# A change to a kernel

A Trainium2 kernel in raw Bass. Each change is traced through the code before it is run; then its result is given, and at the end why.

## The inputs

The reference program's inputs, by name, type and shape:

~~~text
x: float32 [10000, 128]
adj: float32 [10000, 10000]
L0_gnn_item_feat: float32 [10000, 128]
L0_gnn_W_item: float32 [128, 128]
L0_gnn_b_item: float32 [128]
L0_gnn_W_user: float32 [128, 128]
L0_gnn_b_user: float32 [128]
L0_ffn_Wg: float32 [128, 8]
L0_ffn_bg: float32 [8]
L0_ffn_bias: float32 [8]
L0_ffn_W1: float32 [8, 128, 256]
L0_ffn_b1: float32 [8, 256]
L0_ffn_W2: float32 [8, 256, 128]
L0_ffn_b2: float32 [8, 128]
~~~

## The kernel

This version passes the check below. Parts that the changes do not touch are left out, as marked.

~~~python
from contextlib import ExitStack
import concourse.bass as bass
from concourse import mybir
F32 = mybir.dt.float32
F32R = mybir.dt.float32r
U32 = mybir.dt.uint32
ALU = mybir.AluOpType
ACT = mybir.ActivationFunctionType
P = 128
N = 10000
D = 128
E = 8
H = 256
HC = E * H // P
BLOCK = 512
FULL = N // BLOCK
LAST = N - FULL * BLOCK
BLOCKS = FULL + 1
Q = 4
assert LAST > 0 and BLOCK == Q * P and LAST % (2 * Q) == 0
TILES = -(-N // P)
CHUNKS = [3] * 23 + [2] * 5
CH = len(CHUNKS)
FIRST = [sum(CHUNKS[:c]) for c in range(CH + 1)]
RING = 4
AHEAD_HI, AHEAD_LO = 3, 2
assert sum(CHUNKS) == TILES and CH % RING == 0
GROUPS = -(-TILES // 4)
HR = 4
ITEMS = HR - 1
H_AHEAD = 3
QUARTER = HC * P // 4
EPS = 1e-5
TURN_X1, TURN_LN, GATE, TURN_C, TURN_X, USER = 5, 13, 19, 28, 60, 70
LAYER1 = [30 + round(4.08 * k) for k in range(HC)]
LAYER2 = [s + 9 for s in LAYER1]
RESULT = LAYER2[-1] - TILES
W1_AT = 8
LOAD_X, LOAD_XT = 12, 23
assert LAYER1[-1] - TILES < TURN_LN and RESULT + 1 < LAYER2[0] and LAYER1[-1] < 2 * TILES
C_ID, C_WU, C_WG, C_B1, C_BU, C_IOTA, C_END = 0, 128, 256, 264, 280, 281, 313
S_WI, S_B2, S_BG, S_BIAS, S_END = 0, 128, 256, 288, 320
def chunk_of(slot):
    return next(c for c in range(CH) if slot < FIRST[c + 1])
def width(b):
    return LAST if isinstance(b, int) and b == BLOCKS - 1 else BLOCK
def build(nc, adjT, adjT_last, itemT, x, x_last, xT, xT_last, w1, w2, consts, item_bias, selectors, start,
          outT, outT_last):
    with ExitStack() as ctx:
        def sb(name, shape, dt=F32):
            return ctx.enter_context(nc.sbuf_tensor(name, shape, dt))
        def ps(name):
            return ctx.enter_context(nc.psum_tensor(name, [P, BLOCK], F32))
        def sem(name):
            return ctx.enter_context(nc.semaphore(name))
        raw = sb("raw", [P, RING, max(CHUNKS) * BLOCK])
        adj_hi = sb("adj_hi", [P, RING, max(CHUNKS) * BLOCK], F32R)
        adj_lo = sb("adj_lo", [P, RING, max(CHUNKS) * BLOCK], F32R)
        h_hi = sb("h_hi", [P, TILES, D], F32R)
        h_lo = sb("h_lo", [P, TILES, D], F32R)
        w1_hi = sb("w1_hi", [P, HC * P], F32R)
        w1_lo = sb("w1_lo", [P, HC * P], F32R)
        w2_sb = sb("w2_sb", [P, HC * P])
        cst = sb("cst", [P, C_END])
        gate_bias = sb("gate_bias", [P, Q, E])
        wg_hi = sb("wg_hi", [P, E], F32R)
        wg_lo = sb("wg_lo", [P, E], F32R)
        select = sb("select", [2 * E, E, P], F32R)
        b2_hi = sb("b2_hi", [2 * E, D], F32R)
        b2_lo = sb("b2_lo", [2 * E, D], F32R)
        rows = sb("rows", [P, Q, D])
        cols = sb("cols", [P, BLOCK])
        xT_sb = sb("xT_sb", [P, BLOCK])
        x1T = sb("x1T", [P, BLOCK])
        x1T_old = sb("x1T_old", [P, BLOCK])
        out_sb = sb("out_sb", [P, BLOCK])
        w1_raw = [x1T_old, out_sb, x1T, cols]
        ln_hi = sb("ln_hi", [P, BLOCK], F32R)
        ln_lo = sb("ln_lo", [P, BLOCK], F32R)
        pre = sb("pre", [P, 2, BLOCK])
# ... lines 81 to 93 left out
        egap = sb("egap", [P, Q])
        den = sb("den", [P, Q])
        wt = sb("wt", [P, 2, Q])
        hot = sb("hot", [P, 2, Q, E])
        comb = sb("comb", [P, Q, E])
        comb_hi = sb("comb_hi", [P, Q, E], F32R)
        comb_two = sb("comb_two", [P, Q, 2 * E])
        combT = sb("combT", [2 * E, BLOCK], F32R)
        ident = cst[:, C_ID:C_ID + P]
        wuT = cst[:, C_WU:C_WU + D]
        wg = cst[:, C_WG:C_WG + E]
        b1 = cst[:, C_B1:C_B1 + HC]
        b_user = cst[:, C_BU:C_BU + 1]
        iota = cst[:, C_IOTA:C_IOTA + Q * E].rearrange("p (q e) -> p q e", q=Q)
        wiT = xT_sb[:, S_WI:S_WI + D]
        b2_raw = xT_sb[0:2 * E, S_B2:S_B2 + D]
        bg = xT_sb[:, S_BG:S_BG + Q * E].rearrange("p (q e) -> p q e", q=Q)
        bias = xT_sb[:, S_BIAS:S_BIAS + Q * E].rearrange("p (q e) -> p q e", q=Q)
        item_bc = hid_sb[:, ITEMS, :]
        acc = ps("acc")
        y = ps("y")
        hid = [ps(f"hid{i}") for i in range(2)]
        wgt = [ps(f"wgt{i}") for i in range(2)]
        turn_a = ps("turn_a")
        turn_b = ps("turn_b")
        const_loaded = sem("const_loaded")
        item_loaded = [sem(f"item_loaded{i}") for i in range(ITEMS)]
        w1_loaded = sem("w1_loaded")
        w2_loaded = sem("w2_loaded")
        select_made = sem("select_made")
        small_made = sem("small_made")
        half_made = sem("half_made")
        h_made = sem("h_made")
        h_full = sem("h_full")
        h_hi_made = sem("h_hi_made")
        h_lo_made = sem("h_lo_made")
        w_hi_made = sem("w_hi_made")
        w_lo_made = sem("w_lo_made")
        raw_loaded = [sem(f"raw_loaded{i}") for i in range(RING)]
        hi_ready = sem("hi_ready")
        lo_ready = sem("lo_ready")
# ... lines 135 to 160 left out
        comb_turned = sem("comb_turned")
        combT_ready = sem("combT_ready")
# ... lines 163 to 170 left out
        ROUTER_STEPS = 11
        SMALL = 5
        CONSTS = 4
        def upto(b, age, per, i):
            return b * per + (i + 1 - age * per)
        block = ctx.enter_context(nc.Block())
        @block.sync
        def _(sp):
            def of(full, last, b):
                if isinstance(b, int) and b == BLOCKS - 1:
                    return last
                return full[bass.ds(b, 1)].rearrange("a p n -> (a p) n")
            def load_items(g):
                if g >= ITEMS:
                    sp.wait_ge(h_made, g - ITEMS + 1)
                n = min(4, TILES - 4 * g) * P
                sp.dma_start(hid_sb[:, g % ITEMS, 0:n], itemT[:, 4 * g * P:4 * g * P + n])\
                  .then_inc(item_loaded[g % ITEMS], 16)
            def load_adj(b, c):
                w = width(b)
                sp.dma_start(raw[:, c % RING, 0:CHUNKS[c] * w],
                             of(adjT, adjT_last, b)[:, FIRST[c] * w:FIRST[c + 1] * w])\
                  .then_inc(raw_loaded[c % RING], 16)
            def load_x(b):
                w = width(b)
                if not (isinstance(b, int) and b == 0):
                    sp.wait_ge(ln_turned, b)
                sp.dma_start(rows[0:w // Q, :, :].rearrange("p q d -> p (q d)"), of(x, x_last, b))\
                  .then_inc(x_loaded, 16)
            def load_xT(b):
                w = width(b)
                if isinstance(b, int) and b == 0:
                    sp.wait_ge(h_full, GROUPS)
                else:
                    sp.wait_ge(x1_ready, b)
                sp.dma_start(xT_sb[:, 0:w], of(xT, xT_last, b)).then_inc(xT_loaded, 16)
            def store(b, age):
                w = width(b - age)
                sp.wait_ge(out_ready, b - (age - 1))
                sp.dma_start(of(outT, outT_last, b - age), out_sb[:, 0:w]).then_inc(out_stored, 16)
            def iteration(b, adj, next_adj, old):
                for c in range(CH):
                    if c + RING < CH and adj:
                        sp.wait_ge(lo_ready, upto(b, 0, CH, c))
                        load_adj(b, c + RING)
                    elif c + RING >= CH and next_adj:
                        sp.wait_ge(lo_ready, upto(b, 0, CH, c))
                        load_adj(b + 1, c + RING - CH)
                    if adj and c == LOAD_X:
                        load_x(b)
                    if adj and c == LOAD_XT:
                        load_xT(b)
                    if old and c == chunk_of(RESULT) + 3:
                        store(b, 2)
                    if isinstance(b, int) and b == 0:
                        for g in range(ITEMS, GROUPS):
                            if c == chunk_of(max(4 * (g - ITEMS - H_AHEAD), 0)):
                                load_items(g)
            sp.dma_start(xT_sb[:, 0:S_END], start).then_inc(const_loaded, 16)
            sp.dma_start(cst[:, :], consts).then_inc(const_loaded, 16)
            load_items(0)
            sp.dma_start(item_bc, item_bias).then_inc(const_loaded, 16)
            sp.dma_start(pre[0:2 * E, :, :].rearrange("p a b -> p (a b)"), selectors).then_inc(const_loaded, 16)
            load_adj(0, 0)
            load_items(1)
            load_items(2)
            for c in range(1, RING):
                load_adj(0, c)
            for i in range(4):
                sp.dma_start(w1_raw[i][:, :], w1[:, i * QUARTER:(i + 1) * QUARTER]).then_inc(w1_loaded, 16)
            sp.dma_start(w2_sb[:, :], w2).then_inc(w2_loaded, 16)
            iteration(0, True, True, False)
            iteration(1, True, True, False)
            with sp.Fori(2, BLOCKS - 2) as b:
                iteration(b, True, True, True)
            iteration(BLOCKS - 2, True, True, True)
            iteration(BLOCKS - 1, True, False, True)
            store(BLOCKS, 2)
            store(BLOCKS + 1, 2)
            sp.wait_ge(out_stored, 16 * BLOCKS)
        @block.tensor
        def _(pe):
            def product(out, hi, lo, m_hi, m_lo, start, stop):
                pe.matmul(out, hi, m_hi, start=start, stop=False)
                pe.matmul(out, hi, m_lo, start=False, stop=False)
                return pe.matmul(out, lo, m_hi, start=False, stop=stop)
            def make_h(g):
                if g == 0:
                    pe.wait_ge(const_loaded, 16 * CONSTS)
                if g >= 2:
                    pe.wait_ge(h_full, g - 1)
                pe.wait_ge(item_loaded[g % ITEMS], 16 * (g // ITEMS + 1))
                for t in range(min(4, TILES - 4 * g)):
                    mm = pe.matmul(hid[g % 2][:, t * D:(t + 1) * D], hid_sb[:, g % ITEMS, t * P:(t + 1) * P], wiT,
                                   start=True, stop=True)
                mm.then_inc(h_made, 1)
            def turn(out, source, rows_in, done):
                for q in range(Q):
                    mm = pe.transpose(out(q), source(q), ident[0:rows_in, 0:rows_in])
                mm.then_inc(done, 1)
            def adj_tile(b, t):
                w = width(b)
                c = chunk_of(t)
                i = t - FIRST[c]
                if isinstance(b, int) and b == 0 and t % 4 == 0:
                    pe.wait_ge(h_hi_made, t // 4 + 1)
                    pe.wait_ge(h_lo_made, t // 4 + 1)
                if i == 0:
                    pe.wait_ge(hi_ready, upto(b, 0, CH, c))
                    pe.wait_ge(lo_ready, upto(b, 0, CH, c))
                at = slice(i * w, (i + 1) * w)
                mm = product(acc[:, 0:w], h_hi[:, t, :], h_lo[:, t, :],
                             adj_hi[:, c % RING, at], adj_lo[:, c % RING, at],
                             start=(t == 0), stop=(t == TILES - 1))
                if i == CHUNKS[c] - 1:
                    mm.then_inc(chunk_used, 1)
            def gate(b, age):
                u = width(b - age) // Q
                pe.wait_ge(ln_lo_made, upto(b, age, 1, 0))
                for q in range(Q):
                    mm = product(turn_a[0:u, q * E:(q + 1) * E], ln_hi[:, q * u:(q + 1) * u],
                                 ln_lo[:, q * u:(q + 1) * u], wg_hi[:, :], wg_lo[:, :], start=True, stop=True)
                mm.then_inc(gate_done, 1)
            def layer1(b, age, k):
                w = width(b - age)
                if k == 0:
                    pe.wait_ge(w_lo_made, 4)
                if k >= 2:
                    pe.wait_ge(pre_ready, upto(b, age, HC, k - 2))
                at = slice(k * P, (k + 1) * P)
                product(hid[k % 2][:, 0:w], w1_hi[:, at], w1_lo[:, at], ln_hi[:, 0:w], ln_lo[:, 0:w],
                        start=True, stop=True).then_inc(hid_done, 1)
            def spread_weights(b, age, e):
                w = width(b - age)
                if e == 0:
                    pe.wait_ge(combT_ready, upto(b, age, 1, 0))
                if e >= 2:
                    pe.wait_ge(hid_ready, upto(b, age, HC, 2 * e - 3))
                pe.matmul(wgt[e % 2][:, 0:w], select[:, e, :], combT[:, 0:w],
                          start=True, stop=True).then_inc(wgt_done, 1)
            def layer2(b, age, k):
                w = width(b - age)
                if k == 0:
                    if not (isinstance(b, int) and b == 1):
                        pe.wait_ge(out_ready, upto(b, 2, 1, 0))
                    pe.matmul(y[:, 0:w], b2_hi[:, :], combT[:, 0:w], start=True, stop=False)
                    pe.matmul(y[:, 0:w], b2_lo[:, :], combT[:, 0:w], start=False, stop=False)
                pe.wait_ge(hid_ready, upto(b, age, HC, k))
                pe.matmul(y[:, 0:w], w2_sb[:, k * P:(k + 1) * P], hid_sb[:, k % HR, 0:w],
                          start=False, stop=(k == HC - 1)).then_inc(hid_used, 1)
            def iteration(b, adj, prev, old):
                w = width(b)
                u = width(b - 1) // Q
                for s in range(TILES):
                    if isinstance(b, int) and b == 0 and s % 4 == 0 and s // 4 + H_AHEAD < GROUPS:
                        make_h(s // 4 + H_AHEAD)
                    if prev and s == TURN_X1:
                        pe.wait_ge(x1_ready, upto(b, 1, 1, 0))
                        turn(lambda q: turn_a[0:u, q * D:(q + 1) * D],
                             lambda q: x1T[:, q * u:(q + 1) * u], P, x1_turned)
                    if prev and s == TURN_LN:
                        pe.wait_ge(x1_normed, upto(b, 1, 1, 0))
                        turn(lambda q: turn_b[:, q * u:(q + 1) * u], lambda q: rows[0:u, q, :], u, ln_turned)
                    if prev and s == GATE:
                        gate(b, 1)
                    if prev and s == TURN_C:
                        pe.wait_ge(comb_ready, upto(b, 1, 1, 0))
                        turn(lambda q: turn_b[0:2 * E, q * u:(q + 1) * u],
                             lambda q: comb_two[0:u, q, :], u, comb_turned)
                    for age in (1, 2):
                        slot = s + (age - 1) * TILES
                        for k in range(HC):
                            if (prev, old)[age - 1] and slot == LAYER1[k]:
                                layer1(b, age, k)
                                if k % 2 == 0:
                                    spread_weights(b, age, k // 2)
                            if (prev, old)[age - 1] and slot == LAYER2[k]:
                                layer2(b, age, k)
                    if adj and s == TURN_X:
                        pe.wait_ge(x_normed, upto(b, 0, 1, 0))
                        turn(lambda q: turn_a[:, q * (w // Q):(q + 1) * (w // Q)],
                             lambda q: rows[0:w // Q, q, :], w // Q, x_turned)
                    if adj and s == USER:
                        pe.wait_ge(xcols_ready, upto(b, 0, 1, 0))
                        pe.matmul(acc[:, 0:w], wuT, cols[:, 0:w], start=False, stop=False)
                    if adj:
                        if s == 0 and prev:
                            pe.wait_ge(acc_read, upto(b, 1, 1, 0))
                        adj_tile(b, s)
                if adj:
                    pe.drain().then_inc(acc_done, 1)
            for g in range(H_AHEAD):
                make_h(g)
            iteration(0, True, False, False)
            pe.wait_ge(small_made, SMALL)
            pe.wait_ge(select_made, 1)
            pe.wait_ge(w2_loaded, 16)
            iteration(1, True, True, False)
            with pe.Fori(2, BLOCKS - 1) as b:
# ... lines 370 to 374 left out
        def _(act):
            def copy(out, in_):
                return act.activation(out, in_, ACT.Copy)
            def hi(b, c):
                act.wait_ge(raw_loaded[c % RING], b * (16 * CH // RING) + 16 * (c // RING + 1))
                if not (isinstance(b, int) and b == 0 and c < RING):
                    act.wait_ge(chunk_used, b * CH + (c - RING + 1))
                n = CHUNKS[c] * width(b)
                copy(adj_hi[:, c % RING, 0:n], raw[:, c % RING, 0:n]).then_inc(hi_ready, 1)
            def h_hi_part(g):
                n = min(4, TILES - 4 * g)
                act.wait_ge(h_full, g + 1)
                copy(h_hi[:, 4 * g:4 * g + n, :].rearrange("p t d -> p (t d)"),
                     pre[:, g % 2, 0:n * D]).then_inc(h_hi_made, 1)
            def normalise(source, i, u, done):
                for q in range(Q):
                    last = act.activation(rows[0:u, q, :], source(q), ACT.Identity,
                                          bias=shift[0:u, i, q:q + 1], scale=rstd[0:u, i, q:q + 1])
                last.then_inc(done, 1)
            def relu_hidden(b, age, k):
                w = width(b - age)
                act.wait_ge(hid_done, upto(b, age, HC, k))
                if k >= 2:
                    act.wait_ge(hid_ready, upto(b, age, HC, k - 2))
                act.activation(pre[:, k % 2, 0:w], hid[k % 2][:, 0:w], ACT.Relu,
                               bias=b1[:, k:k + 1]).then_inc(pre_ready, 1)
            def iteration(b, adj, next_adj, prev, old):
                w = width(b)
                wp = width(b - 1)
                for c in range(CH):
                    if adj and c + AHEAD_HI < CH:
                        hi(b, c + AHEAD_HI)
                    elif next_adj and c + AHEAD_HI >= CH:
                        hi(b + 1, c + AHEAD_HI - CH)
                    if isinstance(b, int) and b == 0:
                        for g in range(H_AHEAD, GROUPS):
                            if c == chunk_of(4 * (g - H_AHEAD)):
                                h_hi_part(g)
                        if W1_AT <= c < W1_AT + 4:
                            i = c - W1_AT
                            act.wait_ge(w1_loaded, 64)
                            copy(w1_hi[:, i * QUARTER:(i + 1) * QUARTER], w1_raw[i][:, :]).then_inc(w_hi_made, 1)
                    if prev and c == chunk_of(TURN_LN) - 1:
                        act.wait_ge(x1_shift, upto(b, 1, 1, 0))
                        normalise(lambda q: turn_a[0:wp // Q, q * D:(q + 1) * D], 0, wp // Q, x1_normed)
                    if prev and c == chunk_of(TURN_LN):
                        act.wait_ge(ln_turned, upto(b, 1, 1, 0))
                        copy(ln_hi[:, 0:wp], turn_b[:, 0:wp]).then_inc(ln_hi_made, 1)
                        copy(cols[:, 0:wp], turn_b[:, 0:wp]).then_inc(ln_cols, 1)
                    if prev and c == chunk_of(GATE) + 2:
                        act.wait_ge(gap_ready, upto(b, 1, 1, 0))
                        act.activation(egap[:, :], gap[:, :], ACT.Exp).then_inc(egap_ready, 1)
                    if prev and c == chunk_of(TURN_C):
                        act.wait_ge(comb_turned, upto(b, 1, 1, 0))
                        copy(combT[:, 0:wp], turn_b[0:2 * E, 0:wp]).then_inc(combT_ready, 1)
                    for age in (1, 2):
                        for k in range(HC):
                            slot = LAYER1[k] - (age - 1) * TILES
                            if (prev, old)[age - 1] and 0 <= slot < TILES and chunk_of(slot) == c:
                                relu_hidden(b, age, k)
                    if adj and c == chunk_of(TURN_X) - 2:
                        act.wait_ge(x_shift, upto(b, 0, 1, 0))
                        normalise(lambda q: rows[0:w // Q, q, :], 1, w // Q, x_normed)
                    if adj and c == chunk_of(TURN_X):
                        act.wait_ge(x_turned, upto(b, 0, 1, 0))
                        copy(cols[:, 0:w], turn_a[:, 0:w]).then_inc(xcols_ready, 1)
                if adj:
                    act.wait_ge(acc_done, upto(b, 0, 1, 0))
                    act.activation(cols[:, 0:w], acc[:, 0:w], ACT.Relu, bias=b_user).then_inc(acc_read, 1)
            act.wait_ge(const_loaded, 16 * CONSTS)
            copy(select[:, :, :].rearrange("p e m -> p (e m)"),
                 pre[0:2 * E, :, :].rearrange("p a b -> p (a b)")).then_inc(select_made, 1)
            copy(b2_hi[:, :], b2_raw).then_inc(small_made, 1)
            copy(wg_hi[:, :], wg).then_inc(small_made, 1)
            hi(0, 0)
            for g in range(H_AHEAD):
                h_hi_part(g)
            for c in range(1, AHEAD_HI):
                hi(0, c)
# ... lines 454 to 462 left out
        def _(pool):
            def root(i, steps, count, rooted):
                pool.wait_ge(steps, count)
                pool.tensor_tensor(rstd[:, i, :], var_eps[:, i, :], minus_half[:, :], ALU.pow).then_inc(rooted, 1)
            pool.memset(minus_half[:, :], -0.5).then_inc(half_made, 1)
            pool.wait_ge(half_made, 1)
            root(1, x_stats, 3, x_rstd)
            with pool.Fori(1, BLOCKS) as b:
                root(0, x1_stats, upto(b, 1, 3, 2), x1_rstd)
                root(1, x_stats, upto(b, 0, 3, 2), x_rstd)
            root(0, x1_stats, 3 * BLOCKS, x1_rstd)
        @block.vector
        def _(dve):
            def lo(b, c):
                dve.wait_ge(hi_ready, upto(b, 0, CH, c))
                n = CHUNKS[c] * width(b)
                dve.tensor_tensor(adj_lo[:, c % RING, 0:n], raw[:, c % RING, 0:n],
                                  adj_hi[:, c % RING, 0:n], ALU.subtract).then_inc(lo_ready, 1)
            def h_with_bias(g):
                n = min(4, TILES - 4 * g) * D
                dve.wait_ge(h_made, g + 1)
                if g == 0:
                    dve.wait_ge(select_made, 1)
                if g >= 2:
                    dve.wait_ge(h_lo_made, g - 1)
                dve.tensor_tensor(pre[:, g % 2, 0:n], hid[g % 2][:, 0:n], item_bc[:, 0:n], ALU.add)\
                   .then_inc(h_full, 1)
            def h_lo_part(g):
                n = min(4, TILES - 4 * g)
                dve.wait_ge(h_hi_made, g + 1)
                dve.tensor_tensor(h_lo[:, 4 * g:4 * g + n, :].rearrange("p t d -> p (t d)"),
                                  pre[:, g % 2, 0:n * D],
                                  h_hi[:, 4 * g:4 * g + n, :].rearrange("p t d -> p (t d)"),
                                  ALU.subtract).then_inc(h_lo_made, 1)
            def carry_wait():
                dve.memset(spacer[:, :], 0.0)
            def moments_of(source, i, u, b, age, steps):
                for q in range(Q):
                    last = dve.bn_stats(stats[0:u, i, q, :], source(q))
                last.then_inc(steps, 1)
                dve.wait_ge(steps, upto(b, age, 3, 0))
                carry_wait()
                for q in range(Q):
                    last = dve.bn_aggr(moments[0:u, i, q, :], stats[0:u, i, q, :])
                last.then_inc(steps, 1)
                dve.wait_ge(steps, upto(b, age, 3, 1))
                dve.tensor_scalar(var_eps[0:u, i, :], moments[0:u, i, :, 1], EPS, None, ALU.add).then_inc(steps, 1)
            def shift_of(i, u, b, age, rooted, done):
                dve.wait_ge(rooted, upto(b, age, 1, 0))
                dve.scalar_tensor_tensor(out=shift[0:u, i, :], in0=moments[0:u, i, :, 0], scalar=-1.0,
                                         in1=rstd[0:u, i, :], op0=ALU.mult, op1=ALU.mult).then_inc(done, 1)
            def wide(v):
                return v.broadcast_to([P, Q, E])
            def router_steps(b, age, step):
                def then(instruction):
                    nonlocal step
                    step += 1
                    instruction.then_inc(router, 1)
                    dve.wait_ge(router, upto(b, age, ROUTER_STEPS, step - 1))
                return then
            def route_top(b, age):
# ... lines 524 to 531 left out
                then(last)
                dve.tensor_tensor(gap[:, :], top[:, :, 1], top[:, :, 0], ALU.subtract).then_inc(gap_ready, 1)
                for q in range(Q):
                    last = dve.max_index(top_at[:, q, :], top[:, q, :], logits[:, q, :])
                then(last)
                then(dve.tensor_copy(top_f[:, :, :], top_at[:, :, 0:2]))
                for j in range(2):
                    last = dve.tensor_tensor(hot[:, j, :, :], iota, wide(top_f[:, :, j:j + 1]), ALU.is_equal)
                last.then_inc(router, 1)
            def route_weights(b, age):
                then = router_steps(b, age, 5)
# ... lines 543 to 545 left out
                then(dve.tensor_tensor(wt[:, 1, :], egap[:, :], wt[:, 0, :], ALU.mult))
                for j in range(2):
                    last = dve.tensor_tensor(hot[:, j, :, :], hot[:, j, :, :],
                                             wide(wt[:, j, :].unsqueeze(2)), ALU.mult)
                then(last)
                then(dve.tensor_tensor(comb[:, :, :], hot[:, 0, :, :], hot[:, 1, :, :], ALU.add))
                then(dve.tensor_copy(comb_hi[:, :, :], comb[:, :, :]))
                dve.tensor_copy(comb_two[:, :, 0:E], comb_hi[:, :, :].bitcast(F32))
                dve.tensor_tensor(comb_two[:, :, E:2 * E], comb[:, :, :], comb_hi[:, :, :].bitcast(F32),
                                  ALU.subtract).then_inc(comb_ready, 1)
            def weigh(b, age, k):
                w = width(b - age)
                dve.wait_ge(pre_ready, upto(b, age, HC, k))
                if k % 2 == 0:
                    dve.wait_ge(wgt_done, upto(b, age, E, k // 2))
                if k >= HR:
                    dve.wait_ge(hid_used, upto(b, age, HC, k - HR))
                dve.tensor_tensor(hid_sb[:, k % HR, 0:w], pre[:, k % 2, 0:w], wgt[k // 2 % 2][:, 0:w],
                                  ALU.mult).then_inc(hid_ready, 1)
            def result(b, age):
                w = width(b - age)
                dve.wait_ge(hid_used, upto(b, age, HC, HC - 1))
                dve.wait_ge(old_ready, upto(b, age, 1, 0))
                if not (isinstance(b, int) and b == age):
                    dve.wait_ge(out_stored, upto(b, age + 1, 16, 15))
                dve.tensor_tensor(out_sb[:, 0:w], y[:, 0:w], x1T_old[:, 0:w], ALU.add).then_inc(out_ready, 1)
            def keep_x1(b, age):
                w = width(b - age)
                if not (isinstance(b, int) and b == age):
                    dve.wait_ge(out_ready, upto(b, age + 1, 1, 0))
                dve.wait_ge(x1_ready, upto(b, age, 1, 0))
                dve.tensor_copy(x1T_old[:, 0:w], x1T[:, 0:w]).then_inc(old_ready, 1)
            def iteration(b, adj, next_adj, prev, old):
                w = width(b)
                u = width(b - 1) // Q
                for c in range(CH):
                    if adj and c + AHEAD_LO < CH:
                        lo(b, c + AHEAD_LO)
                    elif next_adj and c + AHEAD_LO >= CH:
                        lo(b + 1, c + AHEAD_LO - CH)
                    if isinstance(b, int) and b == 0:
                        for g in range(H_AHEAD, GROUPS):
                            if c == chunk_of(4 * (g - H_AHEAD)):
                                h_with_bias(g)
                                h_lo_part(g)
                        if W1_AT <= c < W1_AT + 4:
                            at = slice((c - W1_AT) * QUARTER, (c - W1_AT + 1) * QUARTER)
                            dve.wait_ge(w_hi_made, c - W1_AT + 1)
                            dve.tensor_tensor(w1_lo[:, at], w1_raw[c - W1_AT][:, :], w1_hi[:, at],
                                              ALU.subtract).then_inc(w_lo_made, 1)
                    if prev and c == chunk_of(TURN_X1):
                        dve.wait_ge(x1_turned, upto(b, 1, 1, 0))
                        moments_of(lambda q: turn_a[0:u, q * D:(q + 1) * D], 0, u, b, 1, x1_stats)
                    if prev and c == chunk_of(TURN_X1) + 1:
                        shift_of(0, u, b, 1, x1_rstd, x1_shift)
                    if prev and c == chunk_of(TURN_LN) + 1:
                        dve.wait_ge(ln_cols, upto(b, 1, 1, 0))
                        dve.tensor_tensor(ln_lo[:, 0:Q * u], cols[:, 0:Q * u], ln_hi[:, 0:Q * u], ALU.subtract)\
                           .then_inc(ln_lo_made, 1)
                    if prev and c == chunk_of(GATE) + 1:
                        route_top(b, 1)
                    if prev and c == chunk_of(GATE) + 2:
                        route_weights(b, 1)
                    for age in (1, 2):
                        for k in range(HC):
                            slot = LAYER1[k] - (age - 1) * TILES
                            if (prev, old)[age - 1] and 0 <= slot < TILES and chunk_of(slot) == c:
                                weigh(b, age, k)
                    if old and c == chunk_of(RESULT) + 1:
                        result(b, 2)
                    if prev and c == chunk_of(RESULT) + 2:
                        keep_x1(b, 1)
                    if adj and c == chunk_of(TURN_X) - 4:
                        dve.wait_ge(x_loaded, upto(b, 0, 16, 15))
                        moments_of(lambda q: rows[0:w // Q, q, :], 1, w // Q, b, 0, x_stats)
                    if adj and c == chunk_of(TURN_X) - 3:
                        shift_of(1, w // Q, b, 0, x_rstd, x_shift)
                if adj:
                    dve.wait_ge(acc_read, upto(b, 0, 1, 0))
                    if prev:
                        dve.wait_ge(old_ready, upto(b, 1, 1, 0))
                    dve.wait_ge(xT_loaded, upto(b, 0, 16, 15))
                    dve.tensor_tensor(x1T[:, 0:w], cols[:, 0:w], xT_sb[:, 0:w], ALU.add).then_inc(x1_ready, 1)
            dve.memset(var_eps[:, :, :], 1.0)
            dve.memset(logits[:, :, :], 0.0)
            dve.wait_ge(const_loaded, 16 * CONSTS)
            dve.tensor_tensor(gate_bias[:, :, :], bg, bias, ALU.add).then_inc(small_made, 1)
            for g in range(H_AHEAD):
                h_with_bias(g)
                if g == 0:
                    lo(0, 0)
                h_lo_part(g)
            dve.wait_ge(small_made, 3)
            dve.tensor_tensor(b2_lo[:, :], b2_raw, b2_hi[:, :], ALU.subtract).then_inc(small_made, 1)
            dve.tensor_tensor(wg_lo[:, :], wg, wg_hi[:, :], ALU.subtract).then_inc(small_made, 1)
            for c in range(1, AHEAD_LO):
                lo(0, c)
            iteration(0, True, True, False, False)
            iteration(1, True, True, True, False)
            iteration(2, True, True, True, True)
# ... lines 646 to 651 left out
def kernel(**inputs):
    import numpy as np
    import concourse.bacc as bacc
    from concourse.bass_utils import run_bass_kernel_spmd as run
    a = {k: np.asarray(v) for k, v in inputs.items()}
    x, adj = a["x"], a["adj"]
    f32 = np.float32
    pad = TILES * P - N
    def by_block(v, layout):
        full = [layout(v[b * BLOCK:(b + 1) * BLOCK]) for b in range(FULL)]
        return np.stack(full), layout(v[FULL * BLOCK:])
    def adj_layout(v):
        t = np.zeros((TILES * P, len(v)), f32)
        t[:N] = v.T
        return t.reshape(TILES, P, len(v)).transpose(1, 0, 2).reshape(P, TILES * len(v))
    adj_t, adj_t_last = by_block(adj, adj_layout)
    x_rows, x_rows_last = by_block(x, lambda v: v.reshape(Q, -1, D).transpose(1, 0, 2).reshape(-1, Q * D))
    x_t, x_t_last = by_block(x, lambda v: v.T)
    item_t = np.pad(a["L0_gnn_item_feat"], ((0, pad), (0, 0))).T
    consts = np.zeros((P, C_END), f32)
    consts[:, C_ID:C_ID + P] = np.eye(P, dtype=f32)
    consts[:, C_WU:C_WU + D] = a["L0_gnn_W_user"].T
    consts[:, C_WG:C_WG + E] = a["L0_ffn_Wg"]
    consts[:, C_B1:C_B1 + HC] = a["L0_ffn_b1"].reshape(HC, P).T
    consts[:, C_BU] = a["L0_gnn_b_user"]
    consts[:, C_IOTA:C_IOTA + Q * E] = np.tile(np.arange(E, dtype=f32), Q)
    start = np.zeros((P, S_END), f32)
    start[:, S_WI:S_WI + D] = a["L0_gnn_W_item"].T
    start[0:2 * E, S_B2:S_B2 + D] = np.concatenate([a["L0_ffn_b2"], a["L0_ffn_b2"]], axis=0)
    start[:, S_BG:S_BG + Q * E] = np.tile(a["L0_ffn_bg"], Q)
    start[:, S_BIAS:S_BIAS + Q * E] = np.tile(a["L0_ffn_bias"], Q)
    selectors = np.zeros((2, E, E, P), f32)
    for e in range(E):
        selectors[:, e, e, :] = 1.0
    arrays = {
        "adjT": adj_t,
        "adjT_last": adj_t_last,
        "itemT": item_t,
        "x": x_rows,
        "x_last": x_rows_last,
        "xT": x_t,
        "xT_last": x_t_last,
        "w1": a["L0_ffn_W1"].transpose(1, 0, 2).reshape(D, E * H),
        "w2": a["L0_ffn_W2"].reshape(HC, P, D).transpose(1, 0, 2).reshape(P, HC * D),
        "consts": consts,
        "item_bias": np.tile(a["L0_gnn_b_item"], (P, 4)),
        "selectors": selectors.reshape(2 * E, E * P),
        "start": start,
    }
    nc = bacc.Bacc("TRN2", target_bir_lowering=False, num_devices=1, dynamic_dma_scratch_size=1024)
    feed, args = {}, []
    for name, array in arrays.items():
        feed[name + "_dram"] = np.ascontiguousarray(array)
        args.append(nc.dram_tensor(name + "_dram", array.shape, F32, kind="ExternalInput").ap())
    for name, shape in (("outT_dram", (FULL, D, BLOCK)), ("outT_last_dram", (D, LAST))):
        args.append(nc.dram_tensor(name, shape, F32, kind="ExternalOutput").ap())
# ... lines 708 to 713 left out
~~~

## The check

Each version is built for the chip and then run in the instruction-level simulator with its race detector on. The run must end, and the outputs must be finite and agree with the reference within bounds. A version can fail by a data race, a semaphore race, a deadlock, NaN or inf, wrong values, a read of memory that it has not written, or a refusal by the build. The simulator fills memory that was never written with NaN and refuses most reads of bytes that still belong to an earlier tile.

## Change 1, to the kernel above

~~~diff
--- before.py
+++ after.py
@@ -31,11 +31,16 @@
 H_AHEAD = 3
 QUARTER = HC * P // 4
 EPS = 1e-5
+TAIL = N - (TILES - 1) * P
+QUAD = 32
+assert 0 < TAIL <= QUAD and P == 4 * QUAD
+CR = 2 * QUAD
+assert 2 * E <= QUAD
 TURN_X1, TURN_LN, GATE, TURN_C, TURN_X, USER = 5, 13, 19, 28, 60, 70
 LAYER1 = [30 + round(4.08 * k) for k in range(HC)]
 LAYER2 = [s + 9 for s in LAYER1]
 RESULT = LAYER2[-1] - TILES
-W1_AT = 8
+W1_AT = 12
 LOAD_X, LOAD_XT = 12, 23
 assert LAYER1[-1] - TILES < TURN_LN and RESULT + 1 < LAYER2[0] and LAYER1[-1] < 2 * TILES
 C_ID, C_WU, C_WG, C_B1, C_BU, C_IOTA, C_END = 0, 128, 256, 264, 280, 281, 313
@@ -65,9 +70,8 @@
         gate_bias = sb("gate_bias", [P, Q, E])
         wg_hi = sb("wg_hi", [P, E], F32R)
         wg_lo = sb("wg_lo", [P, E], F32R)
-        select = sb("select", [2 * E, E, P], F32R)
-        b2_hi = sb("b2_hi", [2 * E, D], F32R)
-        b2_lo = sb("b2_lo", [2 * E, D], F32R)
+        select = sb("select", [CR, E, P], F32R)
+        b2_both = sb("b2_both", [CR, D], F32R)
         rows = sb("rows", [P, Q, D])
         cols = sb("cols", [P, BLOCK])
         xT_sb = sb("xT_sb", [P, BLOCK])
@@ -97,8 +101,8 @@
         hot = sb("hot", [P, 2, Q, E])
         comb = sb("comb", [P, Q, E])
         comb_hi = sb("comb_hi", [P, Q, E], F32R)
-        comb_two = sb("comb_two", [P, Q, 2 * E])
-        combT = sb("combT", [2 * E, BLOCK], F32R)
+        comb_two = sb("comb_two", [P, Q, 2, QUAD])
+        combT = sb("combT", [CR, BLOCK], F32R)
         ident = cst[:, C_ID:C_ID + P]
         wuT = cst[:, C_WU:C_WU + D]
         wg = cst[:, C_WG:C_WG + E]
@@ -106,7 +110,7 @@
         b_user = cst[:, C_BU:C_BU + 1]
         iota = cst[:, C_IOTA:C_IOTA + Q * E].rearrange("p (q e) -> p q e", q=Q)
         wiT = xT_sb[:, S_WI:S_WI + D]
-        b2_raw = xT_sb[0:2 * E, S_B2:S_B2 + D]
+        b2_raw = xT_sb[0:CR, S_B2:S_B2 + D]
         bg = xT_sb[:, S_BG:S_BG + Q * E].rearrange("p (q e) -> p q e", q=Q)
         bias = xT_sb[:, S_BIAS:S_BIAS + Q * E].rearrange("p (q e) -> p q e", q=Q)
         item_bc = hid_sb[:, ITEMS, :]
@@ -122,6 +126,7 @@
         w2_loaded = sem("w2_loaded")
         select_made = sem("select_made")
         small_made = sem("small_made")
+        zeros_made = sem("zeros_made")
         half_made = sem("half_made")
         h_made = sem("h_made")
         h_full = sem("h_full")
@@ -223,22 +228,26 @@
                     if old and c == chunk_of(RESULT) + 3:
                         store(b, 2)
                     if isinstance(b, int) and b == 0:
-                        for g in range(ITEMS, GROUPS):
-                            if c == chunk_of(max(4 * (g - ITEMS - H_AHEAD), 0)):
+                        for g in range(ITEMS + H_AHEAD, GROUPS):
+                            if c == chunk_of(4 * (g - ITEMS - H_AHEAD)):
                                 load_items(g)
+                        if 4 <= c < 8:
+                            i = c - 4
+                            sp.dma_start(w1_raw[i][:, :], w1[:, i * QUARTER:(i + 1) * QUARTER]).then_inc(w1_loaded, 16)
+                        if c == 10:
+                            sp.dma_start(w2_sb[:, :], w2).then_inc(w2_loaded, 16)
             sp.dma_start(xT_sb[:, 0:S_END], start).then_inc(const_loaded, 16)
             sp.dma_start(cst[:, :], consts).then_inc(const_loaded, 16)
             load_items(0)
             sp.dma_start(item_bc, item_bias).then_inc(const_loaded, 16)
-            sp.dma_start(pre[0:2 * E, :, :].rearrange("p a b -> p (a b)"), selectors).then_inc(const_loaded, 16)
+            sp.dma_start(pre[0:CR, :, :].rearrange("p a b -> p (a b)"), selectors).then_inc(const_loaded, 16)
             load_adj(0, 0)
             load_items(1)
             load_items(2)
             for c in range(1, RING):
                 load_adj(0, c)
-            for i in range(4):
-                sp.dma_start(w1_raw[i][:, :], w1[:, i * QUARTER:(i + 1) * QUARTER]).then_inc(w1_loaded, 16)
-            sp.dma_start(w2_sb[:, :], w2).then_inc(w2_loaded, 16)
+            for g in range(ITEMS, ITEMS + H_AHEAD):
+                load_items(g)
             iteration(0, True, True, False)
             iteration(1, True, True, False)
             with sp.Fori(2, BLOCKS - 2) as b:
@@ -279,9 +288,11 @@
                     pe.wait_ge(hi_ready, upto(b, 0, CH, c))
                     pe.wait_ge(lo_ready, upto(b, 0, CH, c))
                 at = slice(i * w, (i + 1) * w)
-                mm = product(acc[:, 0:w], h_hi[:, t, :], h_lo[:, t, :],
-                             adj_hi[:, c % RING, at], adj_lo[:, c % RING, at],
-                             start=(t == 0), stop=(t == TILES - 1))
+                if t < TILES - 1:
+                    mm = product(acc[:, 0:w], h_hi[:, t, :], h_lo[:, t, :],
+                                 adj_hi[:, c % RING, at], adj_lo[:, c % RING, at], start=(t == 0), stop=False)
+                else:
+                    mm = pe.matmul(acc[:, 0:w], h_hi[:, t, :], adj_hi[:, c % RING, at], start=False, stop=True)
                 if i == CHUNKS[c] - 1:
                     mm.then_inc(chunk_used, 1)
             def gate(b, age):
@@ -313,8 +324,7 @@
                 if k == 0:
                     if not (isinstance(b, int) and b == 1):
                         pe.wait_ge(out_ready, upto(b, 2, 1, 0))
-                    pe.matmul(y[:, 0:w], b2_hi[:, :], combT[:, 0:w], start=True, stop=False)
-                    pe.matmul(y[:, 0:w], b2_lo[:, :], combT[:, 0:w], start=False, stop=False)
+                    pe.matmul(y[:, 0:w], b2_both[:, :], combT[:, 0:w], start=True, stop=False)
                 pe.wait_ge(hid_ready, upto(b, age, HC, k))
                 pe.matmul(y[:, 0:w], w2_sb[:, k * P:(k + 1) * P], hid_sb[:, k % HR, 0:w],
                           start=False, stop=(k == HC - 1)).then_inc(hid_used, 1)
@@ -335,8 +345,8 @@
                         gate(b, 1)
                     if prev and s == TURN_C:
                         pe.wait_ge(comb_ready, upto(b, 1, 1, 0))
-                        turn(lambda q: turn_b[0:2 * E, q * u:(q + 1) * u],
-                             lambda q: comb_two[0:u, q, :], u, comb_turned)
+                        turn(lambda q: turn_b[0:CR, q * u:(q + 1) * u],
+                             lambda q: comb_two[0:u, q, :, :].rearrange("p r e -> p (r e)"), u, comb_turned)
                     for age in (1, 2):
                         slot = s + (age - 1) * TILES
                         for k in range(HC):
@@ -402,14 +412,15 @@
                 w = width(b)
                 wp = width(b - 1)
                 for c in range(CH):
+                    if isinstance(b, int) and b == 0:
+                        for g in range(H_AHEAD, GROUPS):
+                            if c == chunk_of(4 * (g - H_AHEAD)):
+                                h_hi_part(g)
                     if adj and c + AHEAD_HI < CH:
                         hi(b, c + AHEAD_HI)
                     elif next_adj and c + AHEAD_HI >= CH:
                         hi(b + 1, c + AHEAD_HI - CH)
                     if isinstance(b, int) and b == 0:
-                        for g in range(H_AHEAD, GROUPS):
-                            if c == chunk_of(4 * (g - H_AHEAD)):
-                                h_hi_part(g)
                         if W1_AT <= c < W1_AT + 4:
                             i = c - W1_AT
                             act.wait_ge(w1_loaded, 64)
@@ -426,7 +437,7 @@
                         act.activation(egap[:, :], gap[:, :], ACT.Exp).then_inc(egap_ready, 1)
                     if prev and c == chunk_of(TURN_C):
                         act.wait_ge(comb_turned, upto(b, 1, 1, 0))
-                        copy(combT[:, 0:wp], turn_b[0:2 * E, 0:wp]).then_inc(combT_ready, 1)
+                        copy(combT[:, 0:wp], turn_b[0:CR, 0:wp]).then_inc(combT_ready, 1)
                     for age in (1, 2):
                         for k in range(HC):
                             slot = LAYER1[k] - (age - 1) * TILES
@@ -443,8 +454,8 @@
                     act.activation(cols[:, 0:w], acc[:, 0:w], ACT.Relu, bias=b_user).then_inc(acc_read, 1)
             act.wait_ge(const_loaded, 16 * CONSTS)
             copy(select[:, :, :].rearrange("p e m -> p (e m)"),
-                 pre[0:2 * E, :, :].rearrange("p a b -> p (a b)")).then_inc(select_made, 1)
-            copy(b2_hi[:, :], b2_raw).then_inc(small_made, 1)
+                 pre[0:CR, :, :].rearrange("p a b -> p (a b)")).then_inc(select_made, 1)
+            copy(b2_both[:, :], b2_raw).then_inc(small_made, 1)
             copy(wg_hi[:, :], wg).then_inc(small_made, 1)
             hi(0, 0)
             for g in range(H_AHEAD):
@@ -475,9 +486,15 @@
         def _(dve):
             def lo(b, c):
                 dve.wait_ge(hi_ready, upto(b, 0, CH, c))
-                n = CHUNKS[c] * width(b)
-                dve.tensor_tensor(adj_lo[:, c % RING, 0:n], raw[:, c % RING, 0:n],
-                                  adj_hi[:, c % RING, 0:n], ALU.subtract).then_inc(lo_ready, 1)
+                w = width(b)
+                n = (CHUNKS[c] - (c == CH - 1)) * w
+                last = dve.tensor_tensor(adj_lo[:, c % RING, 0:n], raw[:, c % RING, 0:n],
+                                         adj_hi[:, c % RING, 0:n], ALU.subtract)
+                if c == CH - 1:
+                    low = slice(2 * QUAD, P)
+                    last = dve.tensor_tensor(adj_hi[low, c % RING, n:n + w], raw[low, c % RING, n:n + w],
+                                             adj_hi[low, c % RING, n:n + w], ALU.subtract)
+                last.then_inc(lo_ready, 1)
             def h_with_bias(g):
                 n = min(4, TILES - 4 * g) * D
                 dve.wait_ge(h_made, g + 1)
@@ -490,10 +507,16 @@
             def h_lo_part(g):
                 n = min(4, TILES - 4 * g)
                 dve.wait_ge(h_hi_made, g + 1)
-                dve.tensor_tensor(h_lo[:, 4 * g:4 * g + n, :].rearrange("p t d -> p (t d)"),
-                                  pre[:, g % 2, 0:n * D],
-                                  h_hi[:, 4 * g:4 * g + n, :].rearrange("p t d -> p (t d)"),
-                                  ALU.subtract).then_inc(h_lo_made, 1)
+                last = dve.tensor_tensor(h_lo[:, 4 * g:4 * g + n, :].rearrange("p t d -> p (t d)"),
+                                         pre[:, g % 2, 0:n * D],
+                                         h_hi[:, 4 * g:4 * g + n, :].rearrange("p t d -> p (t d)"),
+                                         ALU.subtract)
+                if g == GROUPS - 1:
+                    n -= 1
+                    for low in (slice(QUAD, 2 * QUAD), slice(3 * QUAD, P)):
+                        last = dve.tensor_tensor(h_hi[low, TILES - 1, :], pre[low, g % 2, n * D:(n + 1) * D],
+                                                 h_hi[low, TILES - 1, :], ALU.subtract)
+                last.then_inc(h_lo_made, 1)
             def carry_wait():
                 dve.memset(spacer[:, :], 0.0)
             def moments_of(source, i, u, b, age, steps):
@@ -513,6 +536,8 @@
                                          in1=rstd[0:u, i, :], op0=ALU.mult, op1=ALU.mult).then_inc(done, 1)
             def wide(v):
                 return v.broadcast_to([P, Q, E])
+            def twice(v):
+                return v.unsqueeze(2).broadcast_to([P, Q, 2, E])
             def router_steps(b, age, step):
                 def then(instruction):
                     nonlocal step
@@ -549,9 +574,11 @@
                                              wide(wt[:, j, :].unsqueeze(2)), ALU.mult)
                 then(last)
                 then(dve.tensor_tensor(comb[:, :, :], hot[:, 0, :, :], hot[:, 1, :, :], ALU.add))
+                dve.wait_ge(zeros_made, 1)
                 then(dve.tensor_copy(comb_hi[:, :, :], comb[:, :, :]))
-                dve.tensor_copy(comb_two[:, :, 0:E], comb_hi[:, :, :].bitcast(F32))
-                dve.tensor_tensor(comb_two[:, :, E:2 * E], comb[:, :, :], comb_hi[:, :, :].bitcast(F32),
+                hi = twice(comb_hi[:, :, :].bitcast(F32))
+                dve.tensor_copy(comb_two[:, :, :, 0:E], hi)
+                dve.tensor_tensor(comb_two[:, :, :, E:2 * E], twice(comb[:, :, :]), hi,
                                   ALU.subtract).then_inc(comb_ready, 1)
             def weigh(b, age, k):
                 w = width(b - age)
@@ -579,15 +606,17 @@
                 w = width(b)
                 u = width(b - 1) // Q
                 for c in range(CH):
+                    makes_h = [g for g in range(H_AHEAD, GROUPS) if c == chunk_of(4 * (g - H_AHEAD))]
+                    if isinstance(b, int) and b == 0:
+                        for g in makes_h:
+                            h_with_bias(g)
                     if adj and c + AHEAD_LO < CH:
                         lo(b, c + AHEAD_LO)
                     elif next_adj and c + AHEAD_LO >= CH:
                         lo(b + 1, c + AHEAD_LO - CH)
                     if isinstance(b, int) and b == 0:
-                        for g in range(H_AHEAD, GROUPS):
-                            if c == chunk_of(4 * (g - H_AHEAD)):
-                                h_with_bias(g)
-                                h_lo_part(g)
+                        for g in makes_h:
+                            h_lo_part(g)
                         if W1_AT <= c < W1_AT + 4:
                             at = slice((c - W1_AT) * QUARTER, (c - W1_AT + 1) * QUARTER)
                             dve.wait_ge(w_hi_made, c - W1_AT + 1)
@@ -628,6 +657,7 @@
                     dve.tensor_tensor(x1T[:, 0:w], cols[:, 0:w], xT_sb[:, 0:w], ALU.add).then_inc(x1_ready, 1)
             dve.memset(var_eps[:, :, :], 1.0)
             dve.memset(logits[:, :, :], 0.0)
+            dve.memset(comb_two[:, :, :, :], 0.0).then_inc(zeros_made, 1)
             dve.wait_ge(const_loaded, 16 * CONSTS)
             dve.tensor_tensor(gate_bias[:, :, :], bg, bias, ALU.add).then_inc(small_made, 1)
             for g in range(H_AHEAD):
@@ -636,7 +666,7 @@
                     lo(0, 0)
                 h_lo_part(g)
             dve.wait_ge(small_made, 3)
-            dve.tensor_tensor(b2_lo[:, :], b2_raw, b2_hi[:, :], ALU.subtract).then_inc(small_made, 1)
+            dve.tensor_tensor(b2_both[QUAD:CR, :], b2_raw[QUAD:CR, :], b2_both[QUAD:CR, :], ALU.subtract).then_inc(small_made, 1)
             dve.tensor_tensor(wg_lo[:, :], wg, wg_hi[:, :], ALU.subtract).then_inc(small_made, 1)
             for c in range(1, AHEAD_LO):
                 lo(0, c)
@@ -656,18 +686,22 @@
     a = {k: np.asarray(v) for k, v in inputs.items()}
     x, adj = a["x"], a["adj"]
     f32 = np.float32
-    pad = TILES * P - N
     def by_block(v, layout):
         full = [layout(v[b * BLOCK:(b + 1) * BLOCK]) for b in range(FULL)]
         return np.stack(full), layout(v[FULL * BLOCK:])
+    def items_padded(v):
+        t = np.zeros((TILES * P, v.shape[1]), f32)
+        t[:N - TAIL] = v[:N - TAIL]
+        for row in range(N - TAIL, TILES * P, QUAD):
+            t[row:row + TAIL] = v[N - TAIL:]
+        return t
     def adj_layout(v):
-        t = np.zeros((TILES * P, len(v)), f32)
-        t[:N] = v.T
+        t = items_padded(v.T)
         return t.reshape(TILES, P, len(v)).transpose(1, 0, 2).reshape(P, TILES * len(v))
     adj_t, adj_t_last = by_block(adj, adj_layout)
     x_rows, x_rows_last = by_block(x, lambda v: v.reshape(Q, -1, D).transpose(1, 0, 2).reshape(-1, Q * D))
     x_t, x_t_last = by_block(x, lambda v: v.T)
-    item_t = np.pad(a["L0_gnn_item_feat"], ((0, pad), (0, 0))).T
+    item_t = items_padded(a["L0_gnn_item_feat"]).T
     consts = np.zeros((P, C_END), f32)
     consts[:, C_ID:C_ID + P] = np.eye(P, dtype=f32)
     consts[:, C_WU:C_WU + D] = a["L0_gnn_W_user"].T
@@ -677,12 +711,13 @@
     consts[:, C_IOTA:C_IOTA + Q * E] = np.tile(np.arange(E, dtype=f32), Q)
     start = np.zeros((P, S_END), f32)
     start[:, S_WI:S_WI + D] = a["L0_gnn_W_item"].T
-    start[0:2 * E, S_B2:S_B2 + D] = np.concatenate([a["L0_ffn_b2"], a["L0_ffn_b2"]], axis=0)
+    for row in (0, E, QUAD, QUAD + E):
+        start[row:row + E, S_B2:S_B2 + D] = a["L0_ffn_b2"]
     start[:, S_BG:S_BG + Q * E] = np.tile(a["L0_ffn_bg"], Q)
     start[:, S_BIAS:S_BIAS + Q * E] = np.tile(a["L0_ffn_bias"], Q)
-    selectors = np.zeros((2, E, E, P), f32)
+    selectors = np.zeros((CR, E, P), f32)
     for e in range(E):
-        selectors[:, e, e, :] = 1.0
+        selectors[[e, E + e], e, :] = 1.0
     arrays = {
         "adjT": adj_t,
         "adjT_last": adj_t_last,
@@ -695,7 +730,7 @@
         "w2": a["L0_ffn_W2"].reshape(HC, P, D).transpose(1, 0, 2).reshape(P, HC * D),
         "consts": consts,
         "item_bias": np.tile(a["L0_gnn_b_item"], (P, 4)),
-        "selectors": selectors.reshape(2 * E, E * P),
+        "selectors": selectors.reshape(CR, E * P),
         "start": start,
     }
     nc = bacc.Bacc("TRN2", target_bir_lowering=False, num_devices=1, dynamic_dma_scratch_size=1024)
~~~

### Trace

1. Inventory, in diff order.
- Constants: TAIL, QUAD=32, CR=64; W1_AT 8→12.
- `select`, `combT` grow to 64 partitions; `b2_both` replaces `b2_hi`/`b2_lo`; `comb_two` becomes [P,Q,2,32]; `b2_raw` has 64 rows; new semaphore `zeros_made`.
- SP: item loads 3..5 move before iteration 0, w1 loads to c=4..7, w2 to c=10; selectors fill 64 rows of `pre`.
- PE: tile 78 becomes one matmul; the bias becomes one matmul; the comb transpose writes 64 rows of `turn_b`.
- ACT: `h_hi_part` goes before `hi`; 64-row copies.
- DVE: `lo` and `h_lo_part` gain in-place subtracts on partition slices; `comb_two` is written twice over and cleared at start; `h_with_bias` goes before `lo`.
- Host: replicated tail rows, b2 rows, selectors.

2. Tail arithmetic. TILES=79, so TAIL=10000-9984=16. `items_padded` places the 16 tail rows at tile-78 partitions 0, 32, 64, 96, and zeros elsewhere. `h_hi[...,78]` becomes h-hi in quadrants 0 and 2, and h-lo in 1 and 3 (`slice(QUAD, 2 * QUAD)`, `slice(3 * QUAD, P)`). `adj_hi` of that tile is hi in 0 and 1, lo in 2 and 3 (`slice(2 * QUAD, P)`). One matmul sums hi·hi + lo·hi + hi·lo + lo·lo. The padding rows have h = item bias, finite, times adj 0. The values are right.

3. Does the adjacency slice match what PE reads? Chunk 27 holds tiles 77 and 78. `n = (2-1)*w`; the in-place write covers n:n+w, and PE at i=1 reads `slice(w, 2w)`. The last block has w=272, with the same formula. The stale second tile of `adj_lo` is never read, since only `adj_hi` enters that matmul. `stop=True` lands on the final accumulation.

4. Ordering of that write. DVE waits `hi_ready`, PE waits both `hi_ready` and `lo_ready`, and `lo_ready` rises on the second subtract. VectorE is strict FIFO by the Trainium skill's PSUM page, so the first subtract is finished as well. ACT rewrites the slot only after `chunk_used`; SP reloads `raw` only after `lo_ready`. Both remain covered.

5. Group 19 in `h_lo_part`: n=3 tiles (76..78). The first subtract reads `h_hi` of all three; the next two write `h_hi[32:64,78]` and `h_hi[96:128,78]` with no wait between. Is this a write over bytes still being read? Both are VectorE instructions, the read first. The VectorE page of the Trainium skill says the next op does not start until the pipe empties; its warning concerns a read after a write. No later subtract reads another's output: 32:64 and 96:128 are disjoint. Other places do wait on DVE's own increments before overwriting (`old_ready`, `h_lo_made`), so some risk with the detector remains, though program order is read before write. ACT's earlier write of `h_hi` is covered by `h_hi_made`>=20. PE at t=76 waits `h_lo_made`>=20, raised by the last one.

6. Are the operands legal? Slices start at 32, 96 and 64, and both SBUF inputs of each op start in the same quadrant, so the differing-quadrant hazard does not arise. In-place output coincides element for element with in1. Outputs are F32R as before.

7. Bias path. `b2_raw` rows 0:8, 8:16, 32:40, 40:48 hold b2, and 16:32 and 48:64 come as zeros from `start`. ACT rounds all 64 rows. DVE waits `small_made`>=3 (ACT 2, gate_bias 1), then turns rows 32:64 into the low part. The count ends 2+1+1+1=5=SMALL. `combT` rows are hi, lo, zeros, hi, lo, zeros, so the product is (hi+lo)·b2hi + (hi+lo)·b2lo. Select has ones in rows e and 8+e only, giving hi+lo once.

8. Are the zero columns of `comb_two` written? The memset covers the whole tensor; the data writes touch 0:8 and 8:16 of each half. `zeros_made`>=1 is waited before those writes. The transpose reads [u, 64] with the two inner dims contiguous and writes 64 rows of `turn_b`; the copy reads exactly those. The `twice` input is Q stride 8, 2 stride 0, E stride 1: three free dims, within the 3-D pattern named for tensor_tensor. The output is Q stride 64, 2 stride 32, E. The new inner `hi` in DVE collides with nothing printed. `comb_hi` is read after `then` waited. Whatever route_top and the left-out part of route_weights do does not touch the printed names' new shape; those lines are unseen.

9. SP start. load_items(3) waits `h_made`>=1, (4) >=2, (5) >=3. make_h(2) needs `h_full`>=1, which needs `select_made` from ACT and `const_loaded` 64, all issued earlier on SP. Item 2 is loaded earlier too. No cycle. `item_loaded[0]` for g=3 can rise only after make_h(0), which followed the wait for 16, so no two DMAs mix on it.

10. SP in iteration 0. g=6 at c=0: it needs `h_made`>=4, which is make_h(3) at s=0, needing item 3, already issued. g=10: s=16, c=5, `h_made`>=8 is make_h(7) at s=16; PE arrives through tiles of chunk 5, whose lo SP has just waited for. g=19: s=52, c=17, same shape. make_h(6) at s=12 needs item 6, issued at c=0.

11. ACT/DVE reorder. At c=0, g=3: DVE waits `h_made`>=4; PE's make_h(3) needs `h_full`>=2, given at start. `h_hi_part(3)` needs `h_full`>=4, from DVE's new first action. Then hi(3), lo(2): lo(2) needs `hi_ready` 3, already issued. At c=5, g=7 (s=16): PE needs chunk 5's lo, issued at c=3, and make_h(7) needs `h_full`>=6. DVE has finished lo(6) at c=4, needing hi(6), issued by ACT at c=3. Last, g=19 (s=64, c=21): PE needs chunk 21, lo issued at c=19. Groups are four slots apart and chunks at most three, so two groups never share a chunk. No cycle.

12. w1 staging. SP loads at c=4..7 into `x1T_old, out_sb, x1T, cols`; nothing else uses these in block 0 before c=20. ACT waits 64 at c=12; SP at c=7 needs lo 7, done by DVE at c=5. DVE finishes reading `cols` at c=15; ACT overwrites `cols` at c=20 behind `x_shift` (DVE c=17), `x_normed`, `x_turned`. w2 at c=10 is awaited before iteration 1.

13. Reuse of `pre`: selectors are read before `select_made`, which h_with_bias(0) awaits. `xT_sb` is reloaded after `h_full` 20, later than the b2 reads on DVE, and ACT's b2 read is covered by `small_made`. Space changes by -512+768 = +256 bytes per partition, small.

14. Weighing. No cycle, missing producer or wrong value was found. The riskiest new access is the unwaited overwrite of `h_hi[low, TILES - 1, :]` right after a same-engine read; VectorE's in-order execution closes it, with PE held by `pe.wait_ge(h_lo_made, t // 4 + 1)`. If it fails, a data race reported there is the likeliest way. The forecast is a pass.

Verdict before the run: it passes the check (chance of passing: 82 in 100).

### Result

The version failed with a data race.

~~~text
RaceCondition: Single-core race (core 0)
WRITE(h_hi) without proper synchronization with prior op READ(h_hi) which is DVE instruction #85, but this WRITE is only synchronized with DVE instructions through #83.
Prior Instruction I-3755 : DVE TensorTensor wait:S[h_hi_made]>=20 out=[dt.float32r@h_lo_set+9728:[[10112, 128], [1, 384]]] in=[dt.float32@pre_set+512:[[1024, 128], [1, 384]], dt.float32r@h_hi_set+9728:[[10112, 128], [1, 384]]] op=AluOpType.subtract 
Current Instruction I-3756 : DVE TensorTensor out=[dt.float32r@h_hi_set+333568:[[10112, 32], [1, 128]]] in=[dt.float32@pre_set+33536:[[1024, 32], [1, 128]], dt.float32r@h_hi_set+333568:[[10112, 32], [1, 128]]] op=AluOpType.subtract 
~~~

## Trying a fix

Step 5 names the pair: I-3755, DVE #85, reads `h_hi` tiles 76 to 78; I-3756 writes `h_hi[32:64, 78]`, synchronized only through #83. Nothing reads `h_lo[:, 78, :]`, so group 19's first subtract can stop after tile 77. `lo` already splits `adj_hi` so.

~~~diff
--- before.py
+++ after.py
@@ -506,5 +506,5 @@
                    .then_inc(h_full, 1)
             def h_lo_part(g):
-                n = min(4, TILES - 4 * g)
+                n = min(4, TILES - 4 * g) - (g == GROUPS - 1)
                 dve.wait_ge(h_hi_made, g + 1)
                 last = dve.tensor_tensor(h_lo[:, 4 * g:4 * g + n, :].rearrange("p t d -> p (t d)"),
@@ -513,5 +513,4 @@
                                          ALU.subtract)
                 if g == GROUPS - 1:
-                    n -= 1
                     for low in (slice(QUAD, 2 * QUAD), slice(3 * QUAD, P)):
                         last = dve.tensor_tensor(h_hi[low, TILES - 1, :], pre[low, g % 2, n * D:(n + 1) * D],
~~~

For group 19 `n` is 2, so the first subtract touches tiles 76 and 77, and the two in-place subtracts alone touch tile 78 in disjoint partitions. Their `pre` offset stays 2 * D, and `h_lo_made` still reaches 20. Tile 78 of `h_lo` stays unwritten, but its only matmul reads `h_hi`. No semaphore or space changes. The remaining risk is a fault that the first one hid, in the moved loads or the left-out router lines. Chance of passing: 88 in 100.

The patched version passed the check.

The pass confirms the narrowed read together with the unchanged `pre` offset; the patched version was not run on a chip. The patch cures the fault: the overlapping read is gone and no wait is added. It gives up only tile 78 of `h_lo`, which no instruction reads, and keeps the whole of the change. The two subtracts in `lo` already touch disjoint bytes, so no other printed place needs the same mend.

## Why change 1 failed

The deciding rule comes from the message: between VectorE instructions like these two, a write after a read of the same bytes needs synchronization, whatever the program order. Before the change VectorE only read `h_hi` and ScalarE alone wrote it, each part before `h_hi_made`, so no such pair existed.

On a chip, the VectorE page's model holds an instruction whose input start quadrant differs from the last one's. Quadrants run 0, 1, 3, so each write starts after the earlier work has finished. By that model only the checker objects; not run on a chip.

The trace in hindsight. Step 5 found the exact pair and argued for it from "the next op does not start until the pipe empties" and "program order is read before write". It left "some risk with the detector" open and did not settle it. It also left out that page's qualification that a next op that is not held starts earlier; the quadrant rule for held instructions was never applied.

The printed code showed the stricter rule. `keep_x1` waits `out_ready`, DVE's own increment, before overwriting the `x1T_old` that `result` read, and `h_with_bias` waits `h_lo_made` before reusing `pre`. Step 5 noticed such waits, yet step 14 still rested on "VectorE's in-order execution closes it".

The recounted space change of +256 bytes is right.

To carry over. When a write, in place or not, is added after a raw Bass VectorE instruction, intersect its written bytes with what the preceding unwaited instructions read. Under this checker an overlap like this one, where the write touches only part of a wider earlier read, needs a wait that covers the reading instruction, such as one on DVE's own increment, or an explicit drain, or a narrower read, even where the chip's held-instruction model would order the pair.
